# A change to a kernel

A Trainium2 kernel in raw Bass. Each change is traced through the code before it is run; then its result is given, and at the end why.

## The inputs

From the reference program:

~~~python
kernel_name = 'mk_perceiver_d1_seqx_r8_75bda9'
~~~

The reference program's inputs, by name, type and shape:

~~~text
x: float32 [16, 64, 128]
ctx_1024: float32 [16, 1601, 128]
L0_xattn_ln1_g: float32 [128]
L0_xattn_ln1_b: float32 [128]
L0_xattn_ln2_g: float32 [128]
L0_xattn_ln2_b: float32 [128]
L0_xattn_Wq: float32 [128, 1024]
L0_xattn_Wkv: float32 [128, 2048]
L0_xattn_Wo: float32 [1024, 128]
L0_attn_Wq: float32 [256, 128]
L0_attn_Wk: float32 [256, 128]
L0_attn_Wv: float32 [256, 128]
L0_attn_Wo: float32 [128, 256]
L0_attn_lq1: float32 [16, 8]
L0_attn_lk1: float32 [16, 8]
L0_attn_lq2: float32 [16, 8]
L0_attn_lk2: float32 [16, 8]
L0_attn_rms_scale: float32 [16]
L0_ffn_gate_w: float32 [8, 128]
L0_ffn_gate_b: float32 [8]
L0_ffn_expert_w: float32 [8, 128, 128]
L0_ffn_expert_b: float32 [8, 128]
~~~

## The kernel

This version passes the check below. Parts that the changes do not touch are left out, as marked.

~~~python
import concourse.bass as bass
from concourse import mybir
from contextlib import ExitStack
F32 = mybir.dt.float32
F16 = mybir.dt.float16
BF16 = mybir.dt.bfloat16
ALU = mybir.AluOpType
ACT = mybir.ActivationFunctionType
AX = mybir.AxisListType
B, NQ, D = 16, 64, 128
NCTX = 1601
H, DH = 16, 64
COLS = H * NQ
FULL = NCTX // 128
REST = NCTX - FULL * 128
TILES = FULL + 1
UNITS = TILES + 1
LAT = TILES
HALF = COLS // 2
# ... lines 20 to 25 left out
TB = 8
# ... lines 27 to 31 left out
    def plus(self, d):
        return Turn(self.off + d, self.i, self.step)
    def times(self, per, add=0):
# ... lines 35 to 38 left out
    def __init__(self, sem, per=1):
        self.sem, self.per = sem, per
    def upto(self, turn, k=0):
        return turn.times(self.per, k + 1)
MAXIMA = 32
# ... lines 44 to 74 left out
def perceiver(nc, x, ctx_in, ln1_g, ln1_b, ln2_g, ln2_b, Wq, Wkv, Wo, aWq, aWk, aWv, aWo,
              lq1, lk1, lq2, lk2, rms_scale, gate_w, gate_b, expert_w, expert_b, out):
    es = ExitStack()
    with es:
        def sb(name, shape, dt=F32):
            return es.enter_context(nc.sbuf_tensor(name, shape, dt))
        def sem(name, per=1):
            return Signal(es.enter_context(nc.semaphore(name)), per)
        ident = sb("ident", [128, 128])
# ... lines 84 to 87 left out
        rcol = sb("rcol", [128, 8])
# ... lines 89 to 103 left out
        o_sb = part(8192, 2048).rearrange("p (k n) -> p k n", k=2)
# ... lines 105 to 108 left out
        At = part(6144, 1024).rearrange("p (h m) -> p h m", m=64)
        AT = part(7168, 1024).rearrange("p (h n) -> p h n", n=128)
        prod = [part(8192 + 1024 * p, 1024).rearrange("p (e o) -> p e o", o=D) for p in range(2)]
# ... lines 112 to 136 left out
        srow = sb("srow", [1, COLS])
        attnT = sb("attnT", [128, B * NQ])
        st = sb("st", [128, 16, 6])
        sm = sb("sm", [128, 8, 16])
# ... lines 141 to 143 left out
        mhalf = sb("mhalf", [128, 16])
# ... lines 145 to 148 left out
        diag = xres[:].rearrange("p (k j) n -> p k j n", k=2)
        rb = hn[:].rearrange("p t d -> p (t d)")
# ... lines 151 to 169 left out
        o_hi = lT[:].bitcast(F16).rearrange("p (c n) -> p c n", c=2)
        o_lo = ew[:].rearrange("p e o -> p (e o)").bitcast(F16).rearrange("p (c n) -> p c n", c=2)
        eb = sb("eb", [NE, 128])
        S = es.enter_context(nc.psum_tensor("S", [128, 4, 512], F32))
        OA = es.enter_context(nc.psum_tensor("OA", [128, 2, 512], F32))
# ... lines 175 to 197 left out
        rstd_rdy = sem("rstd_rdy")
# ... lines 199 to 209 left out
        oa_free = sem("oa_free")
        pe_item = {k: sem("pe_" + k, n) for k, n in
                   (("q", 4), ("t", 4), ("m", MAXIMA), ("mt", 2), ("sr", 1), ("bc", 2), ("pj", 1))}
        q_hi_done = sem("q_hi_done", 4)
        free = {"q": sem("q_lo_done", 4), "t": sem("t_copied", 4), "m": sem("m_reduced", MAXIMA),
                "mt": sem("m_row", 2), "ol": sem("ol_copied", 2), "sr": sem("recip_done"),
                "bc": sem("rb_copied", 2), "pj": sem("pj_copied", 1)}
        diag_done = sem("diag_done", 2)
        o_normed = sem("o_normed", 2)
        o_hi_done = sem("o_hi_done", 2)
        o_split = sem("o_split", 2)
# ... lines 221 to 227 left out
        srow_done = sem("srow_done")
# ... lines 229 to 233 left out
        def load_raw(sp, turn):
            p = turn.off % 2
            b = turn.times(1)
            first = ctx_in[bass.ds(b, 1), 0:FULL * 128, :] if turn.i is not None else ctx_in[b:b + 1, 0:FULL * 128, :]
            last = ctx_in[bass.ds(b, 1), FULL * 128:NCTX, :] if turn.i is not None else ctx_in[b:b + 1, FULL * 128:NCTX, :]
            sp.dma_start(raw[p][:, 0:FULL, :],
                         first.rearrange("o (p t) d -> p (o t) d", t=FULL)).then_inc(ld_raw[p].sem, 16)
            sp.dma_start(raw[p][0:REST, FULL, :],
                         last.rearrange("o p d -> p (o d)")).then_inc(ld_raw[p].sem, 16)
# ... lines 243 to 250 left out
        def stats_combine(P, n, link, half=0.5, st=st, sm=sm):
            mean_e, var_e, mean_o, var_o = (st[0:P, 0:n, k] for k in (1, 2, 4, 5))
            c = lambda k: sm[0:P, k, 0:n]
            nc.vector.tensor_tensor(c(2), mean_e, mean_o, ALU.subtract)
            nc.vector.tensor_tensor(c(3), var_e, var_o, ALU.add)
            link(nc.vector.tensor_tensor(c(4), mean_e, mean_o, ALU.add))
            nc.vector.tensor_scalar(c(0), c(4), half, None, ALU.mult)
            link(nc.vector.tensor_tensor(c(5), c(2), c(2), ALU.mult))
            link(nc.vector.scalar_tensor_tensor(c(6), c(5), 32.0, c(3), ALU.mult, ALU.add))
            return nc.vector.tensor_scalar(c(7), c(6), 1.0 / D, EPS, ALU.mult, ALU.add)
        def bn(turn, t):
            r = rows_of(t)
            return nc.vector.bn_stats(stc[0:r, t, :], raw[turn.off % 2][0:r, t, :])
        def token_group(t, turn, g):
            if g < 3:
                return t[turn.off % 2][:, 4 * g:4 * g + 4, 1:D]
# ... lines 267 to 272 stand in the diff
        Vb = sb("Vb", [128, 2, 8, 32])
        amx = sb("amx", [128, 4, 4, 2])
        asum = sb("asum", [128, 4, 4, 2])
        arc = sb("arc", [128, 4, 4, 2])
        Ob = sb("Ob", [128, 256])
        Osq = sb("Osq", [128, 256])
        Oc = sb("Oc", [128, 256])
        oms = sb("oms", [128, 3, SH])
        OcT = sb("OcT", [128, 2, 128])
# ... lines 282 to 287 stand in the diff
            "x1t", "x1", "h", "ht", "hcopy",
# ... lines 289 to 295 stand in the diff
        lam_in, lam_exp = sem("lam_in"), sem("lam_exp")
        rms_rdy = sem("rms_rdy")
        LAST = Turn(B - 1)
        def carry(pool, turn, site):
            if turn.i is not None:
# ... lines 301 to 307 stand in the diff
            link(ins)
            stats_combine(128, n, link).then_inc(var_rdy.sem, 1)
            dve.wait_ge(rstd_rdy.sem, turn_no)
            for t in range(n):
                ins = nc.vector.tensor_scalar(hn[:, t, :], xres[:, t, :], sm[:, 0, t:t + 1], sm[:, 1, t:t + 1],
                                              ALU.subtract, ALU.mult)
            return ins
        def small_weights_vector(dve, link):
            dve.wait_ge(ld_a.sem, LD_A)
            for k in range(2):
                ins = nc.vector.tensor_tensor(lp[:, k, :], lv[:, 2 * k, :], lv[:, 2 * k + 1, :], ALU.mult)
            link(ins)
            nc.vector.tensor_reduce(lsum[:], lp[:].rearrange("p k (h d) -> p k h d", d=SD), AX.X, ALU.add)\
              .then_inc(lam_in.sem, 1)
            nc.vector.tensor_scalar(rmsc[:], rmsc[:], 1.0 - 0.8, None, ALU.mult).then_inc(rms_rdy.sem, 1)
# ... lines 323 to 326 left out
        def lambdas_vector(dve, link):
            dve.wait_ge(lam_exp.sem, 1)
            link(nc.vector.tensor_tensor(nlam[:], lexp[:, 1, :], lexp[:, 0, :], ALU.subtract))
            link(nc.vector.tensor_scalar(nlam[:], nlam[:], -0.8, None, ALU.add))
        def small_weights_tensor(pe, g):
# ... lines 332 to 336 left out
            if g < 3:
                for c in range(4):
                    ins = nc.tensor.transpose(w[:, 128 * c:128 * c + 128], wpad[:, g, c, :], ident[:])
            if g == 3:
                for c in range(2):
                    nc.tensor.transpose(w[:, 128 * c:128 * c + 128], wv_sb[:, c, :], ident[:])
                    ins = nc.tensor.transpose(w[:, 256 + 128 * c:384 + 128 * c], woa_sb[:, 128 * c:128 * c + 128],
                                              ident[:])
            if g == 4:
                ins = nc.tensor.transpose(w[:, 0:NE], gw_sb[:], ident[0:NE, 0:NE])
# ... lines 347 to 371 left out
        def wait(eng, name, turn):
            eng.wait_ge(ta[name].sem, ta[name].upto(turn))
        def first(turn):
            return turn.i is None and turn.off == 0
        def more(turn):
            return turn.i is not None or turn.off < TB - 1
        def bc(ap, n):
            return ap.unsqueeze(len(ap.shape)).to_broadcast(list(ap.shape) + [n])
        def tail_vector(dve):
# ... lines 381 to 388 left out
            link(nc.vector.tensor_tensor(xf, S[:, 0:2, :].rearrange("p a n -> p (a n)"), xf, ALU.add))
            layer_norm(dve, link, TB, 3).then_inc(ta["h"].sem, 1)
            def maxima(t):
                wait(dve, "scores", t)
                nc.vector.tensor_reduce(amx[:].rearrange("p g c a -> p (g c a)"),
                                        S[:].rearrange("p g (k m) -> p (g k) m", m=64), AX.X, ALU.max)\
                  .then_inc(ta["max"].sem, 1)
            def shift(t):
                wait(dve, "max", t)
                nc.vector.tensor_tensor(A[:].rearrange("p g c a m -> p (g c a) m"),
                                        S[:].rearrange("p g (k m) -> p (g k) m", m=64),
                                        bc(amx[:].rearrange("p g c a -> p (g c a)"), 64), ALU.subtract)\
                  .then_inc(ta["shifted"].sem, 1)
            def attention(t):
                wait(dve, "exp", t)
                nc.vector.tensor_reduce(asum[:].rearrange("p g c a -> p (g c a)"),
                                        E[:].rearrange("p g c a m -> p (g c a) m"), AX.X, ALU.add)\
                  .then_inc(ta["sums"].sem, 1)
                wait(dve, "sums", t)
                if not first(t):
                    wait(dve, "t2", t.plus(-1))
                nc.vector.reciprocal(arc[:], asum[:]).then_inc(ta["r"].sem, 1)
                wait(dve, "r", t)
                nc.vector.tensor_tensor(arc[:, :, :, 1], arc[:, :, :, 1], nlam[:].rearrange("p (c g) -> p g c", c=4),
                                        ALU.mult).then_inc(ta["r2"].sem, 1)
                nc.vector.tensor_tensor(t1[:], E[:, :, :, 0, :], bc(arc[:, :, :, 0], 64), ALU.mult)\
                  .then_inc(ta["t1"].sem, 1)
                wait(dve, "t1", t)
                wait(dve, "t2", t)
                if not first(t):
                    wait(dve, "at_t", t.plus(-1))
                nc.vector.tensor_tensor(At[:].rearrange("p (c g) m -> p g c m", c=4), t1[:], t2[:], ALU.add)\
                  .then_inc(ta["attn"].sem, 1)
            def mean_squares(t):
                wait(dve, "ob", t)
                nc.vector.tensor_tensor(Osq[:], Ob[:], Ob[:], ALU.mult).then_inc(ta["sq"].sem, 1)
                wait(dve, "sq", t)
                nc.vector.tensor_reduce(oms[:, 0, :], Osq[:].rearrange("p (h d) -> p h d", h=SH), AX.X, ALU.add)\
                  .then_inc(ta["ms"].sem, 1)
                wait(dve, "ms", t)
                nc.vector.tensor_scalar(oms[:, 1, :], oms[:, 0, :], 1.0 / (2 * SD), EPS, ALU.mult, ALU.add)\
                  .then_inc(ta["ms2"].sem, 1)
            def group_norm(t):
                wait(dve, "ms3", t)
                if not first(t):
                    wait(dve, "oct_t", t.plus(-1))
                nc.vector.tensor_tensor(Oc[:].rearrange("p (h d) -> p h d", h=SH),
                                        Ob[:].rearrange("p (h d) -> p h d", h=SH), bc(oms[:, 2, :], 2 * SD),
                                        ALU.mult).then_inc(ta["oc"].sem, 1)
            def residual(t):
                wait(dve, "proj_o", t)
                nc.vector.tensor_tensor(tile_of(xres, t), W[1][:, 256:384], tile_of(xres, t), ALU.add)\
                  .then_inc(ta["x2"].sem, 1)
# ... lines 442 to 457 stand in the diff
            with dve.Fori(0, TB - 3) as i:
                middle(Turn(2, i, 1))
            t = Turn(TB - 1)
            middle(t, following=False)
            residual(t.plus(-1))
            mean_squares(t)
            group_norm(t)
            residual(t)
            wait(dve, "x2", t)
            layer_norm(dve, link, TB, 4).then_inc(ta["h2"].sem, 1)
            L = lambda k: lg[:, k, :, :]
            rk = rank[:].unsqueeze(1).to_broadcast([128, TB, NE])
            wait(dve, "logits", Turn(0))
            link(nc.vector.tensor_tensor(L(0), W[0][:, 0:64].rearrange("p (t e) -> p t e", t=TB),
                                         gbias[:].unsqueeze(1).to_broadcast([128, TB, NE]), ALU.add))
            def largest(src, dst, tmp, mxi, m2i):
                link(nc.vector.tensor_reduce(g1[:, mxi, :], src, AX.X, ALU.max))
                link(nc.vector.tensor_tensor(tmp, src, bc(g1[:, mxi, :], NE), ALU.is_equal))
                link(nc.vector.tensor_tensor(tmp, tmp, rk, ALU.mult))
                link(nc.vector.tensor_reduce(g1[:, m2i, :], tmp, AX.X, ALU.max))
                link(nc.vector.tensor_tensor(dst, tmp, bc(g1[:, m2i, :], NE), ALU.is_equal))
            largest(L(0), L(1), L(2), 0, 1)
            nc.vector.tensor_tensor(L(8), L(0), bc(g1[:, 0, :], NE), ALU.subtract).then_inc(ta["gexp_in"].sem, 1)
            link(nc.vector.scalar_tensor_tensor(L(3), L(1), -3e38, L(0), ALU.mult, ALU.add))
            largest(L(3), L(4), L(2), 2, 1)
            link(nc.vector.tensor_tensor(L(5), L(1), L(4), ALU.add))
            wait(dve, "gexp", Turn(0))
            link(nc.vector.tensor_tensor(L(6), L(9), L(5), ALU.mult))
            link(nc.vector.tensor_reduce(g1[:, 3, :], L(6), AX.X, ALU.add))
            link(nc.vector.reciprocal(g1[:, 2, :], g1[:, 3, :]))
            link(nc.vector.tensor_tensor(L(7), L(6), bc(g1[:, 2, :], NE), ALU.mult))
# ... lines 489 to 499 stand in the diff
                if not first(t):
                    wait(pool, "projv", t.plus(-1))
                src = tile_cols(hT, t).rearrange("p (j n) -> p j n", j=2)
                carry(pool, t, 0 + 0)
                nc.gpsimd.tensor_copy(hTd[:, :, 0, :], src)
                nc.gpsimd.tensor_copy(hTd[:, :, 1, :], src).then_inc(ta["hd"].sem, 1)
            def second_map(t):
                wait(pool, "r2", t)
                nc.gpsimd.tensor_tensor(t2[:], E[:, :, :, 1, :], bc(arc[:, :, :, 1], 64), ALU.mult)\
                  .then_inc(ta["t2"].sem, 1)
            def inverse_rms(t):
                wait(pool, "ms2", t)
                nc.gpsimd.tensor_tensor(oms[:, 2, :], oms[:, 1, :], mhalf[:], ALU.pow).then_inc(ta["ms3"].sem, 1)
# ... lines 513 to 520 left out
            with pool.Fori(0, TB - 2) as i:
                middle(Turn(1, i, 1))
            t = Turn(TB - 1)
            second_map(t)
            inverse_rms(t.plus(-1))
# ... lines 526 to 534 stand in the diff
                    n += 1
                    pool.wait_ge(tail_pool.sem, n)
                pool.wait_ge(ex_b.sem, t + 1)
                nc.gpsimd.tensor_tensor(xb[:, t, :], xb[:, t, :], pr[:, 0, :], ALU.add).then_inc(ex_add.sem, 1)
        def tail_scalar(act):
# ... lines 540 to 546 left out
            def values(t):
                wait(act, "projv", t)
                if first(t):
# ... lines 550 to 552 left out
                nc.scalar.copy(Vb[64:128, :, :, 16:32], v[64:128, :, :, 16:32]).then_inc(ta["vb"].sem, 1)
            def exp(t):
                wait(act, "shifted", t)
                if not first(t):
# ... lines 557 to 564 left out
            def outputs(t):
                wait(act, "pv", t)
                if not first(t):
                    wait(act, "oc", t.plus(-1))
                nc.scalar.copy(Ob[:], W[0][:, 0:256]).then_inc(ta["ob"].sem, 1)
            def columns_out(t):
                wait(act, "oct_t", t)
                nc.scalar.copy(OcT[:].rearrange("p c n -> p (c n)"), W[1][:, 0:256]).then_inc(ta["oct"].sem, 1)
            queries_keys(Turn(0))
            values(Turn(0))
            queries_keys(Turn(1))
# ... lines 576 to 588 stand in the diff
            with act.Fori(0, TB - 3) as i:
                middle(Turn(1, i, 1))
            middle(Turn(TB - 2), next_but_one=False)
            middle(Turn(TB - 1), following=False, next_but_one=False)
            columns_out(Turn(TB - 1))
# ... lines 594 to 599 left out
        def tail_tensor(pe):
            mm = nc.tensor.matmul
            pe.wait_ge(free["pj"].sem, free["pj"].upto(LAST))
            pe.wait_ge(lo_done.sem, lo_done.upto(LAST, LAT))
            for t in range(TB):
                ins = nc.tensor.transpose(S[:, t // 4, 128 * (t % 4):128 * (t % 4) + 128],
                                          attnT[:, 128 * t:128 * t + 128], ident[:])
            ins.then_inc(ta["x1t"].sem, 1)
            wait(pe, "h", Turn(0))
            for t in range(TB):
                ins = nc.tensor.transpose(S[:, 2 + t // 4, 128 * (t % 4):128 * (t % 4) + 128], hn[:, t, :], ident[:])
            ins.then_inc(ta["ht"].sem, 1)
            def project(t):
                if first(t):
                    pe.wait_ge(free["bc"].sem, free["bc"].upto(LAST, 1))
# ... lines 615 to 624 stand in the diff
                ins.then_inc(ta["projqk"].sem, 1)
            def project_values(t):
                wait(pe, "hd", t)
                if first(t):
                    wait(pe, "qk", t)
                for j in range(2):
                    ins = mm(OA[:, 0, 256 * j:256 * j + 256], hTd[:, j, :, :].rearrange("p a n -> p (a n)"), wvaT[:],
                             start=True, stop=True)
                ins.then_inc(ta["projv"].sem, 1)
            def self_scores(t):
                if not first(t):
                    wait(pe, "shifted", t.plus(-1))
                wait(pe, "qk", t)
                for c in range(4):
                    for j in range(2):
                        for g in range(4):
                            r = slice(32 * g, 32 * g + 32)
                            mm(S[64 * j:64 * j + 64, g, 128 * c:128 * c + 128], identb[:, 64 * j:64 * j + 64],
                               mask[:].unsqueeze(1).to_broadcast([128, 2, NQ]), start=True, stop=False)
                            ins = mm(S[64 * j:64 * j + 64, g, 128 * c:128 * c + 128], Qs[r, c, 64 * j:64 * j + 64],
                                     Ks[r, c, j, :, :].rearrange("p a m -> p (a m)"), start=False, stop=True,
                                     tile_position=(32 * g, 64 * j))
# ... lines 647 to 659 stand in the diff
                                 Vb[:, j, h, :], start=True, stop=True)
                ins.then_inc(ta["pv"].sem, 1)
            def transpose_outputs(t):
                wait(pe, "oc", t)
                for c in range(2):
                    ins = nc.tensor.transpose(W[1][:, 128 * c:128 * c + 128], Oc[:, 128 * c:128 * c + 128], ident[:])
                ins.then_inc(ta["oct_t"].sem, 1)
            def project_out(t):
                wait(pe, "oct", t)
                if not first(t):
                    wait(pe, "x2", t.plus(-1))
                for c in range(2):
                    ins = mm(W[1][:, 256:384], OcT[:, c, :], woaT[:, c, :], start=(c == 0), stop=(c == 1))
                ins.then_inc(ta["proj_o"].sem, 1)
            project(Turn(0))
            self_scores(Turn(0))
            project_values(Turn(0))
            project(Turn(1))
            def middle(t, last=True, following=True, next_but_one=True):
# ... lines 679 to 689 stand in the diff
                    project_out(t.plus(-1))
            middle(Turn(0), last=False)
            with pe.Fori(0, TB - 3) as i:
                middle(Turn(1, i, 1))
            middle(Turn(TB - 2), next_but_one=False)
            t = Turn(TB - 1)
            middle(t, following=False, next_but_one=False)
# ... lines 697 to 699 left out
            for t in range(TB):
                ins = nc.tensor.transpose(S[:, t // 4, 128 * (t % 4):128 * (t % 4) + 128], hn[:, t, :], ident[:])
            ins.then_inc(ta["h2t"].sem, 1)
            wait(pe, "h2copy", Turn(0))
            wait(pe, "x2", Turn(TB - 1))
            for t in range(TB):
                ins = mm(W[0][:, NE * t:NE * t + NE], hT[:, 128 * t:128 * t + 128], gwT[:], start=True, stop=True)
            ins.then_inc(ta["logits"].sem, 1)
            def experts(t):
                if t >= 2:
                    pe.wait_ge(ex_prod.sem, t - 1)
                for c in range(2):
                    mm(S[:, 2 * (t % 2) + c, :], hT[:, 128 * t:128 * t + 128],
                       ew[:, 4 * c:4 * c + 4, :].rearrange("p e o -> p (e o)"), start=True, stop=True)
            def expert_bias(t):
                if t >= 2:
                    pe.wait_ge(ex_b.sem, t - 1)
                mm(W[t % 2][:, 0:128], gT[:, 128 * t:128 * t + 128], eb[:], start=True, stop=True)\
                    .then_inc(ex_mm.sem, 1)
# ... lines 719 to 722 left out
            for t in range(TB):
                ins = nc.tensor.transpose(OA[0:NE, t // 4, 128 * (t % 4):128 * (t % 4) + 128], lg[:, 8, t, :], ident[:])
# ... lines 725 to 728 left out
            for t in range(2, TB):
# ... lines 730 to 733 left out
        def _(sp):
            with nc.allow_non_contiguous_dma(reason="columns of gains and biases"):
                for k, v in enumerate((ln1_g, ln1_b, ln2_g, ln2_b)):
                    sp.dma_start(gb[:, k:k + 1], v.rearrange("(p o) -> p o", o=1)).then_inc(ld_gb.sem, 16)
                for k, v in enumerate((ln1_g, ln2_g)):
                    sp.dma_start(g0row[0:1, k, :], v[0:1].rearrange("(o n) -> o n", o=1)).then_inc(ld_gb.sem, 16)
            sp.dma_start(lx[:], x.rearrange("b q d -> q b d")).then_inc(ld_x.sem, 16)
            sp.dma_start(wq_sb[:], Wq).then_inc(ld_w.sem, 16)
            sp.dma_start(wkv_sb[:], Wkv).then_inc(ld_w.sem, 16)
            sp.dma_start(wo_sb[:], Wo.rearrange("(n p) d -> p n d", p=128)).then_inc(ld_w.sem, 16)
            load_raw(sp, Turn(0))
            load_raw(sp, Turn(1))
            sp.wait_ge(padded.sem, 1)
            for j in range(4):
                for kind, wt, r0, r1 in ((0, aWq, 0, 16), (1, aWk, 0, 8), (2, aWk, 8, 16)):
                    src = wt.rearrange("(c j k) d -> j k c d", c=4, j=4)[j, r0:r1]
                    sp.dma_start(wpad[32 * j + r0:32 * j + r1, kind, :, :], src).then_inc(ld_a.sem, 16)
            sp.dma_start(wv_sb[:], aWv.rearrange("(c p) d -> p c d", p=128)).then_inc(ld_a.sem, 16)
            sp.dma_start(woa_sb[:], aWo).then_inc(ld_a.sem, 16)
            for k, v in enumerate((lq1, lk1, lq2, lk2)):
                sp.dma_start(lv[:, k, :], v.rearrange("h (o d) -> o (h d)", o=1).to_broadcast([128, 128]))\
                  .then_inc(ld_a.sem, 16)
            with nc.allow_non_contiguous_dma(reason="one scale per row"):
                for h in range(8):
                    sp.dma_start(rmsc[16 * h:16 * h + 16, :], rms_scale.rearrange("(p o) -> p o", o=1))\
                      .then_inc(ld_a.sem, 16)
            sp.dma_start(gw_sb[:], gate_w).then_inc(ld_a.sem, 16)
            sp.dma_start(gbias[:], gate_b.rearrange("(o e) -> o e", o=1).to_broadcast([128, NE])).then_inc(ld_a.sem, 16)
            sp.dma_start(eb[:], expert_b).then_inc(ld_a.sem, 16)
            with sp.Fori(0, B // 2 - 1) as i:
                for off in (2, 3):
                    n = Turn(off, i)
                    sp.wait_ge(split.sem, split.upto(n.plus(-2), GROUPS - 1))
                    load_raw(sp, n)
            sp.wait_ge(pe_item["bc"].sem, pe_item["bc"].upto(LAST, 1))
            sp.dma_start(xres[:], x.rearrange("(t j) q d -> (j q) t d", j=2)).then_inc(ld_res.sem, 16)
# ... lines 770 to 776 stand in the diff
        def _(dve):
            chain = [0]
            def link(ins):
                chain[0] += 1
                ins.then_inc(dve_link.sem, 1)
                dve.wait_ge(dve_link.sem, chain[0])
            def statistics(turn, u):
# ... lines 784 to 789 left out
                if u == 3:
# ... lines 791 to 796 left out
                    last = stats_combine(128, TILES, step, half=-0.5, st=stc, sm=smc)
                    last.then_inc(stats_ok.sem, 1)
# ... lines 799 to 812 left out
            for k in range(2):
                ins = nc.vector.tensor_scalar(fold[:, k, :], ident[:], gb[:, 2 * k:2 * k + 1], None, ALU.mult)
            link(ins)
            for k in range(2):
                ins = nc.vector.tensor_scalar(fold[0:1, k, :], ones[0:1, :], g0row[0:1, k, :], -1.0, ALU.mult, ALU.mult)
# ... lines 818 to 822 left out
            for rnd in range(2):
                for b in range(B):
                    ins = nc.vector.bn_stats(st[0:NQ, b, :], lx[:, b, :])
                link(ins)
                stats_combine(NQ, B, link).then_inc(var_rdy.sem, 1)
# ... lines 828 to 830 left out
                if rnd == 1:
                    dve.wait_ge(ev_w.sem, FOLDS)
                    nc.vector.tensor_reduce(amax[:, 0:1], wvT[:].rearrange("p n c -> p (n c)"), AX.X, ALU.max,
                                            apply_absolute_value=True)
                    nc.vector.tensor_reduce(amax[:, 1:2], wo_sb[:].rearrange("p n c -> p (n c)"), AX.X, ALU.max,
                                            apply_absolute_value=True).then_inc(amax_rdy.sem, 1)
                dve.wait_ge(rstd_rdy.sem, rnd + 1)
                for b in range(B):
                    ins = nc.vector.tensor_scalar(lx[:, b, :], lx[:, b, :], sm[0:NQ, 0, b:b + 1],
                                                  sm[0:NQ, 1, b:b + 1], ALU.subtract, ALU.mult)
# ... lines 841 to 843 left out
            link(nc.vector.tensor_tensor(wscale[:, 1:2], amax[:, 3:4], amax[:, 4:5], ALU.mult))
            link(nc.vector.tensor_scalar(wscale[:, 1:2], wscale[:, 1:2], 1e-30, DH / WMAX, ALU.max, ALU.mult))
# ... lines 846 to 860 left out
            nc.vector.tensor_tensor(lT_lo[:], lT[:], lT_hi[:], ALU.subtract).then_inc(lat_lo.sem, 1)
# ... lines 862 to 864 left out
            for k in range(2):
                dve.wait_ge(g_hi_rdy.sem, k + 1)
                h = slice(8 * k, 8 * k + 8)
                nc.vector.scalar_tensor_tensor(G_lo[:, h].rearrange("p h c -> p (h c)"),
                                               G[:, h].rearrange("p h c -> p (h c)"), sigma[:, 1:2],
                                               G_hi[:, h].rearrange("p h c -> p (h c)"), ALU.mult, ALU.subtract)\
# ... lines 871 to 873 left out
            nc.vector.tensor_tensor(lk_lo[:], lx[:], lk_hi[:], ALU.subtract).then_inc(lat_lo.sem, 1)
            def queries_low(turn, c):
                dve.wait_ge(q_hi_done.sem, q_hi_done.upto(turn, c))
                cols = slice(c * HALF, (c + 1) * HALF)
                p = turn.off % 2
                nc.vector.tensor_tensor(q_lo[p][:, cols], W[BANK[("q", c)]][:], q_hi[p][:, cols], ALU.subtract)\
                  .then_inc(free["q"].sem, 1)
            def maxima(turn, n):
# ... lines 882 to 886 left out
                nc.vector.tensor_reduce(mx[:, r, c:c + 1], W[BANK[("m", n)]][:, 0:width], AX.X, ALU.max)\
                  .then_inc(free["m"].sem, 1)
                if n == MAXIMA - 1:
                    dve.wait_ge(free["m"].sem, free["m"].upto(turn, n))
                    if not (turn.i is None and turn.off == 0):
                        dve.wait_ge(pe_item["mt"].sem, pe_item["mt"].upto(turn.plus(-1), 1))
                    nc.vector.tensor_reduce(m16[:], mx[:], AX.X, ALU.max, negate=True).then_inc(m16_done.sem, 1)
            def low_part(turn, u):
# ... lines 895 to 897 left out
                nc.vector.tensor_tensor(p_lo[k][0:r, :], src, p_hi[k][0:r, :], ALU.subtract)\
                  .then_inc(lo_done.sem, 1)
            def reciprocals(turn):
                dve.wait_ge(pe_item["sr"].sem, pe_item["sr"].upto(turn))
                nc.vector.reciprocal(rcol[:], W[BANK[("sr", 0)]][:, 0:8]).then_inc(free["sr"].sem, 1)
            def slot(b, prep=True, post=True, stats=True):
                nxt = b.plus(1)
                for u in range(UNITS):
                    if stats:
                        statistics(b.plus(2), u)
                    for kind, k in PLAN[u][0] + PLAN[u][1]:
                        if kind == "q" and prep:
                            queries_low(nxt, k)
                        if kind == "m" and prep:
                            maxima(nxt, k)
                        if kind == "sr" and post:
# ... lines 914 to 918 left out
            for early, late in PLAN:
                for kind, k in early + late:
                    if kind == "q":
                        queries_low(Turn(0), k)
                    if (kind, k) == ("t", 3):
# ... lines 924 to 926 left out
                    if kind == "m":
                        maxima(Turn(0), k)
                        if k in WO_AFTER:
                            h = WO_AFTER[k]
                            dve.wait_ge(ev_w.sem, FOLDS + H + h + 1)
                            nc.vector.scalar_tensor_tensor(WO_lo[:, h, :], wo_banks[h % 4], wscale[:, 0:1],
                                                           WO_hi[:, h, :], ALU.mult, ALU.subtract)\
                              .then_inc(wo_lo_done.sem, 1)
            lambdas_vector(dve, link)
            slot(Turn(0), post=False)
            with dve.Fori(0, B // 2 - 2) as i:
                slot(Turn(1, i))
                slot(Turn(2, i))
# ... lines 940 to 946 stand in the diff
            nc.gpsimd.memset(wpad[:].rearrange("p a b c -> p (a b c)"), 0.0).then_inc(padded.sem, 1)
            nc.gpsimd.memset(sm[:].rearrange("p a b -> p (a b)"), 1.0)
            nc.gpsimd.memset(mhalf[:], -0.5)
            nc.gpsimd.memset(carrier[:], 0.0)
            nc.gpsimd.memset(mask[:], 0.0).then_inc(pool_link.sem, 1)
            nc.gpsimd.memset(ident[:], 0.0).then_inc(pool_link.sem, 1)
            pool.wait_ge(pool_link.sem, 2)
            nc.gpsimd.affine_select(out=ident[:], in_=ident[:], compare_op=ALU.not_equal, fill=1.0, base=0,
                                    pattern=[[-1, 128]], channel_multiplier=1).then_inc(consts.sem, 1)
            pool.wait_ge(consts.sem, 1)
            nc.gpsimd.tensor_copy(identb[:], ident[:])
            nc.gpsimd.tensor_copy(ident16[:], ident[:]).then_inc(consts.sem, 1)
# ... lines 959 to 969 left out
            def inverse_deviation_ctx(turn):
                pool.wait_ge(stats_ok.sem, stats_ok.upto(turn))
                nc.gpsimd.tensor_tensor(smc[:, 1, :], smc[:, 7, :], mhalf[:, 0:TILES], ALU.pow)\
                  .then_inc(rstd_step.sem, 1)
                pool.wait_ge(rstd_step.sem, rstd_step.upto(turn))
                nc.gpsimd.tensor_tensor(smc[:, 2, :], smc[:, 0, :], smc[:, 1, :], ALU.mult)\
                  .then_inc(rstd_ctx.sem, 1)
            def split_tokens(turn):
                for g in range(GROUPS):
                    lo, hi, f = token_group(xk_lo, turn, g), token_group(xk_hi, turn, g), token_group(raw, turn, g)
                    pool.wait_ge(split_hi.sem, split_hi.upto(turn, g))
                    nc.gpsimd.tensor_tensor(lo, f, hi, ALU.subtract).then_inc(split.sem, 1)
# ... lines 982 to 996 left out
            def current_k(turn):
                p = turn.off % 2
                if not (turn.i is None and turn.off < 2):
                    pool.wait_ge(pv_done.sem, pv_done.upto(turn.plus(-2), LAT))
# ... lines 1001 to 1042 stand in the diff
            for k, (c0, c1) in enumerate(((0, 2), (2, 3))):
                pool.wait_ge(amax_rdy.sem, k + 1)
                nc.gpsimd.partition_all_reduce(amax[:, 3 + c0:3 + c1], amax[:, c0:c1], 128, bass.bass_isa.ReduceOp.max)\
                  .then_inc(amax_all.sem, 1)
            pool.wait_ge(lat_lo.sem, 1)
# ... lines 1048 to 1052 left out
            slot(Turn(0), post=False)
            with pool.Fori(0, B // 2 - 2) as i:
                slot(Turn(1, i))
                slot(Turn(2, i))
# ... lines 1057 to 1066 stand in the diff
            for n in range(FOLDS + H):
                act.wait_ge(pe_w.sem, n + 1)
                if n < FOLDS:
                    hp, kind = n // 3, n % 3
                    dst = (wqT[:, hp, :], wkT[:, hp, :], wvT[:, hp, :])[kind]
                    ins = nc.scalar.copy(dst, fold_bank(n)[:, 128:256] if kind == 0 else fold_bank(n))
# ... lines 1073 to 1089 left out
            for k in range(2):
                h = slice(8 * k, 8 * k + 8)
                nc.scalar.activation(G_hi[:, h].rearrange("p h c -> p (h c)"), G[:, h].rearrange("p h c -> p (h c)"),
                                     ACT.Copy, scale=sigma[:, 1:2]).then_inc(g_hi_rdy.sem, 1)
            def reciprocals_out(turn, k):
                act.wait_ge(pe_item["bc"].sem, pe_item["bc"].upto(turn, k))
                nc.scalar.copy(rb[:, k * HALF:(k + 1) * HALF], W[BANK[("bc", k)]][:]).then_inc(free["bc"].sem, 1)
            def outputs_high(turn, k):
                act.wait_ge(o_normed.sem, o_normed.upto(turn, k))
                cols = slice(k * HALF, (k + 1) * HALF)
                nc.scalar.copy(o_hi[:, :, cols], o_sb[:, :, cols]).then_inc(o_hi_done.sem, 1)
            def queries_high(turn, c):
                act.wait_ge(pe_item["q"].sem, pe_item["q"].upto(turn, c))
                p = turn.off % 2
                nc.scalar.copy(q_hi[p][:, c * HALF:(c + 1) * HALF], W[BANK[("q", c)]][:]).then_inc(q_hi_done.sem, 1)
            def transposed(turn, g):
# ... lines 1106 to 1109 left out
                nc.scalar.copy(xT_lo[p][:, 512 * g:512 * g + w], src[:, 512:512 + w]).then_inc(free["t"].sem, 1)
            def shift_row(turn, k):
                act.wait_ge(pe_item["mt"].sem, pe_item["mt"].upto(turn, k))
                nc.scalar.copy(q_hi[turn.off % 2][0:1, k * HALF:(k + 1) * HALF], W[BANK[("mt", k)]][0:1, :])\
                  .then_inc(free["mt"].sem, 1)
# ... lines 1115 to 1122 left out
            def outputs(turn):
                act.wait_ge(pv_done.sem, pv_done.upto(turn, TILES - 1))
                nc.scalar.copy(o_sb[:, 0, :], OA[:].rearrange("p a n -> p (a n)")).then_inc(oa_free.sem, 1)
            def latent_outputs(turn):
                act.wait_ge(pv_done.sem, pv_done.upto(turn, LAT))
                for k in range(2):
                    nc.scalar.copy(o_sb[:, 1, k * HALF:(k + 1) * HALF], W[BANK[("ol", k)]][:])\
                      .then_inc(free["ol"].sem, 1)
            def projected(turn):
# ... lines 1132 to 1134 left out
                nc.scalar.activation(dst, W[BANK[("pj", 0)]][:, 0:NQ], ACT.Copy, scale=wscale[:, 1:2])\
                  .then_inc(free["pj"].sem, 1)
            def side_item(item, nxt, old, prep, post):
                kind, k = item
# ... lines 1139 to 1193 left out
        def _(pe):
            mm = nc.tensor.matmul
            pe.wait_ge(folded.sem, 1)
            pe.wait_ge(ld_w.sem, 48)
            for n in range(FOLDS):
                hp, kind = n // 3, n % 3
# ... lines 1200 to 1205 left out
            for n in range(FOLDS, FOLDS + H):
# ... lines 1207 to 1209 left out
                mm(fold_bank(n), wqT[r, h // 2, :], wkT[r, h // 2, :], start=True, stop=True).then_inc(pe_w.sem, 1)
# ... lines 1211 to 1226 left out
            def bank_free(item, turn):
                bank = BANK[item]
                if bank in last_user:
                    (kind, k), t = last_user[bank]
                    pe.wait_ge(free[kind].sem, free[kind].upto(t, k))
                last_user[bank] = (item, turn)
            def side_item(item, turn):
                kind, k = item
# ... lines 1235 to 1252 left out
                if kind == "m":
# ... lines 1254 to 1256 left out
                    if M_ORDER[k] in ((0, 0), (0, 1), (0, 2), (0, 3)):
                        pe.wait_ge(free["t"].sem, free["t"].upto(turn, c))
# ... lines 1259 to 1270 left out
                if kind == "sr":
                    pe.wait_ge(srow_done.sem, srow_done.upto(turn))
                    for j in range(8):
                        ins = mm(w[:, j:j + 1], srow[:, 128 * j:128 * j + 128], oscale[:], start=True, stop=True)
                if kind == "bc":
                    pe.wait_ge(diag_done.sem, diag_done.upto(turn, k))
                    ins = mm(w[:], ones[:], diag[:, k].rearrange("p j n -> p (j n)"), start=True, stop=True)
                if kind == "pj":
                    pe.wait_ge(o_split.sem, o_split.upto(turn, 1))
# ... lines 1280 to 1286 left out
                ins.then_inc(pe_item[kind].sem, 1)
            def scores(turn, u):
# ... lines 1289 to 1291 left out
                if u == 0:
                    pe.wait_ge(free["mt"].sem, free["mt"].upto(turn, 1))
                    pe.wait_ge(free["q"].sem, free["q"].upto(turn, 3))
# ... lines 1295 to 1298 left out
                cols = [slice(qc + HALF * k, qc + HALF * k + HALF) for k in range(2)]
# ... lines 1300 to 1310 left out
            def weigh(turn, u):
                p, r, kb = turn.off % 2, rows_of(u), pbuf(turn, u)
                pe.wait_ge(lo_done.sem, lo_done.upto(turn, u))
                if u == 0 and not (turn.i is None and turn.off == 0):
                    pe.wait_ge(oa_free.sem, oa_free.upto(turn.plus(-1)))
                if u < LAT:
                    hi, lo, first, last = xk_hi[p][0:r, u, :], xk_lo[p][0:r, u, :], u == 0, u == TILES - 1
                    dst = [OA[:, k, :] for k in range(2)]
                else:
                    pe.wait_ge(curk.sem, curk.upto(turn))
                    hi, lo, first, last = ck_hi[p][:], ck_lo[p][:], True, True
# ... lines 1322 to 1325 left out
                cols = [slice(HALF * k, HALF * k + HALF) for k in range(2)]
# ... lines 1327 to 1391 left out
        args.append(nc.dram_tensor(name, a.shape, mybir.dt.from_np(a.dtype), kind="ExternalInput").ap())
# ... lines 1393 to 1395 left out
~~~

## The check

Each version is built for the chip and then run in the instruction-level simulator with its race detector on. The run must end, and the outputs must be finite and agree with the reference within bounds. A version can fail by a data race, a semaphore race, a deadlock, NaN or inf, wrong values, a read of memory that it has not written, or a refusal by the build. The simulator fills memory that was never written with NaN and refuses most reads of bytes that still belong to an earlier tile.

## Change 1, to the kernel above

~~~diff
--- before.py
+++ after.py
@@ -267,6 +267,29 @@
             return t[turn.off % 2][0:REST, FULL:TILES, 1:D]
         def raw_loaded(turn):
             return (turn.i * 32 if turn.i is not None else 0) + 32 * (turn.off // 2) + 32
+        def denominators(eng, vec, turn):
+            eng.wait_ge(oa_free.sem, oa_free.upto(turn))
+            eng.wait_ge(free["ol"].sem, free["ol"].upto(turn, 1))
+            vec.tensor_tensor(srow[:], o_sb[0:1, 0, :], o_sb[0:1, 1, :], ALU.add).then_inc(srow_done.sem, 1)
+        def diagonals(eng, vec, turn):
+            eng.wait_ge(free["sr"].sem, free["sr"].upto(turn))
+            for k in range(2):
+                vec.tensor_tensor(diag[:, k], ident[:].unsqueeze(1).to_broadcast([128, 4, 128]),
+                                        rcol[:, 4 * k:4 * k + 4].unsqueeze(2).to_broadcast([128, 4, 128]),
+                                        ALU.mult).then_inc(diag_done.sem, 1)
+        def normalise_outputs(eng, vec, turn):
+            for k in range(2):
+                cols = slice(k * HALF, (k + 1) * HALF)
+                eng.wait_ge(free["bc"].sem, free["bc"].upto(turn, k))
+                vec.tensor_tensor(o_sb[:, 0, cols], o_sb[:, 0, cols], rb[:, cols], ALU.mult)
+                vec.tensor_tensor(o_sb[:, 1, cols], o_sb[:, 1, cols], rb[:, cols], ALU.mult)\
+                  .then_inc(o_normed.sem, 1)
+        def outputs_low(eng, vec, turn):
+            for k in range(2):
+                cols = slice(k * HALF, (k + 1) * HALF)
+                eng.wait_ge(o_hi_done.sem, o_hi_done.upto(turn, k))
+                vec.tensor_tensor(o_lo[:, :, cols], o_sb[:, :, cols], o_hi[:, :, cols], ALU.subtract)\
+                  .then_inc(o_split.sem, 1)
         hTd = sb("hTd", [128, 2, 2, 64])
         Qs = sb("Qs", [128, 4, 128])
         Ks = sb("Ks", [128, 4, 2, 2, 64])
@@ -282,6 +305,7 @@
         lg = sb("lg", [128, 10, TB, NE])
         g1 = sb("g1", [128, 4, TB])
         rank = sb("rank", [128, NE])
+        esum = At[:].rearrange("p h m -> p (h m)")[:, 0:D]
         gT = AT[:].rearrange("p h n -> p (h n)")[0:NE, :]
         xb = attnT[:].rearrange("p (t d) -> p t d", d=D)
         ta = {n: sem("ta_" + n) for n in (
@@ -289,7 +313,8 @@
             "hd", "projqk", "projv", "q", "qk", "vb", "scores", "max", "shifted", "exp", "r", "r2",
             "t1", "t2", "sums", "attn", "at_t", "at", "pv", "ob", "sq", "ms", "ms2", "ms3", "oc", "oct_t", "oct", "proj_o",
             "x2", "h2", "h2t", "h2copy", "logits", "gexp_in", "gexp", "gates", "gates_t", "gt")}
-        ex_mm, ex_prod, ex_b, ex_add, ex_out = (sem("ex_" + n) for n in ("mm", "prod", "xb", "add", "out"))
+        ex_mm, ex_prod, ex_b, ex_sum, ex_add, ex_odd, ex_out = (
+            sem("ex_" + n) for n in ("mm", "prod", "xb", "sum", "add", "odd", "out"))
         tail_dve = sem("tail_dve")
         tail_pool = sem("tail_pool")
         wt_t, wt_c = sem("wt_t"), sem("wt_c")
@@ -301,7 +326,8 @@
                 nc.gpsimd.tensor_tensor(carrier[:, site:site + 1], carrier[:, 14:15], carrier[:, 15:16], ALU.mult)
         def inverse_deviation(pool, n):
             pool.wait_ge(var_rdy.sem, n + 1)
-            nc.gpsimd.tensor_tensor(sm[:, 1, :], sm[:, 7, :], mhalf[:], ALU.pow).then_inc(rstd_rdy.sem, 1)
+            w = B if n < 2 else TB
+            nc.gpsimd.tensor_tensor(sm[:, 1, 0:w], sm[:, 7, 0:w], mhalf[:, 0:w], ALU.pow).then_inc(rstd_rdy.sem, 1)
         def layer_norm(dve, link, n, turn_no):
             for t in range(n):
                 ins = nc.vector.bn_stats(st[:, t, :], xres[:, t, :])
@@ -442,16 +468,15 @@
             maxima(Turn(0))
             shift(Turn(0))
             def middle(t, last_but_one=True, last=True, following=True):
+                if last:
+                    mean_squares(t.plus(-1))
+                attention(t)
                 if last_but_one:
                     residual(t.plus(-2))
                 if last:
-                    mean_squares(t.plus(-1))
-                attention(t)
+                    group_norm(t.plus(-1))
                 if following:
                     maxima(t.plus(1))
-                if last:
-                    group_norm(t.plus(-1))
-                if following:
                     shift(t.plus(1))
             middle(Turn(0), last_but_one=False, last=False)
             middle(Turn(1), last_but_one=False)
@@ -489,11 +514,17 @@
             nc.vector.tensor_copy(L(8), L(7)).then_inc(ta["gates"].sem, 1)
             for t in range(TB):
                 dve.wait_ge(ex_mm.sem, t + 1)
-                if t >= 2:
-                    dve.wait_ge(ex_add.sem, t - 1)
+                if t >= 2 and t % 2 == 0:
+                    dve.wait_ge(ex_add.sem, t // 2)
                 nc.vector.tensor_tensor(prod[t % 2][:], S[:, 2 * (t % 2):2 * (t % 2) + 2, :].rearrange(
                     "p a (e o) -> p (a e) o", o=D), bc(lg[:, 7, t, :], D), ALU.mult).then_inc(ex_prod.sem, 1)
                 nc.vector.tensor_tensor(xb[:, t, :], W[t % 2][:, 0:128], xres[:, t, :], ALU.add).then_inc(ex_b.sem, 1)
+                if t % 2 == 1:
+                    dve.wait_ge(ex_prod.sem, t + 1)
+                    nc.vector.tensor_reduce(esum[:], prod[1][:].rearrange("p e o -> p o e"), AX.X, ALU.add)\
+                      .then_inc(ex_sum.sem, 1)
+                    dve.wait_ge(ex_sum.sem, t // 2 + 1)
+                    nc.vector.tensor_tensor(xb[:, t, :], xb[:, t, :], esum[:], ALU.add).then_inc(ex_odd.sem, 1)
         def tail_gpsimd(pool):
             def columns(t):
                 wait(pool, "hcopy", Turn(0))
@@ -526,9 +557,9 @@
             inverse_rms(t)
             inverse_deviation(pool, 3)
             n = 0
-            for t in range(TB):
+            for t in range(0, TB, 2):
                 pool.wait_ge(ex_prod.sem, t + 1)
-                pr = prod[t % 2]
+                pr = prod[0]
                 for m in (4, 2, 1):
                     nc.gpsimd.tensor_tensor(pr[:, 0:m, :], pr[:, 0:m, :], pr[:, m:2 * m, :], ALU.add)\
                       .then_inc(tail_pool.sem, 1)
@@ -576,13 +607,13 @@
             exp(Turn(0))
             def middle(t, last=True, following=True, next_but_one=True):
                 weights(t)
+                if last:
+                    columns_out(t.plus(-1))
                 if following:
                     exp(t.plus(1))
                 outputs(t)
                 if following:
                     values(t.plus(1))
-                if last:
-                    columns_out(t.plus(-1))
                 if next_but_one:
                     queries_keys(t.plus(2))
             middle(Turn(0), last=False)
@@ -615,10 +646,11 @@
                     wait(pe, "hcopy", t)
                 else:
                     wait(pe, "qk", t.plus(-1))
-                    wait(pe, "vb", t.plus(-1))
                     if t.i is not None or t.off >= 2:
                         wait(pe, "ob", t.plus(-2))
                 for kind, dst in ((1, OA[:, 1, :]), (2, W[0][:]), (0, OA[:, 0, :])):
+                    if kind == 0 and not first(t):
+                        wait(pe, "vb", t.plus(-1))
                     for c in range(4):
                         ins = mm(dst[:, 128 * c:128 * c + 128], wpadT[:, kind, c, :], tile_cols(hT, t),
                                  start=True, stop=True)
@@ -647,13 +679,13 @@
                 ins.then_inc(ta["scores"].sem, 1)
             def transpose_attention(t):
                 wait(pe, "attn", t)
+                wait(pe, "vb", t)
                 for h in range(8):
                     ins = nc.tensor.transpose(OA[:, h // 4, 128 * (h % 4):128 * (h % 4) + 128],
                                               At[:, 2 * h:2 * h + 2, :].rearrange("p a m -> p (a m)"), ident[:])
                 ins.then_inc(ta["at_t"].sem, 1)
             def weigh_values(t):
                 wait(pe, "at", t)
-                wait(pe, "vb", t)
                 for j in range(2):
                     for h in range(8):
                         ins = mm(W[0][64 * j:64 * j + 64, 32 * h:32 * h + 32], AT[:, h, 64 * j:64 * j + 64],
@@ -679,11 +711,11 @@
                 if following:
                     self_scores(t.plus(1))
                 transpose_attention(t)
+                if last:
+                    transpose_outputs(t.plus(-1))
                 weigh_values(t)
                 if following:
                     project_values(t.plus(1))
-                if last:
-                    transpose_outputs(t.plus(-1))
                 if next_but_one:
                     project(t.plus(2))
                 if last:
@@ -770,7 +802,8 @@
             sp.wait_ge(free["pj"].sem, free["pj"].upto(LAST))
             sp.dma_start(ew[:], expert_w.rearrange("e d o -> d e o")).then_inc(ld_ew.sem, 16)
             for t in range(TB):
-                sp.wait_ge(ex_add.sem, t + 1)
+                done = ex_odd if t % 2 else ex_add
+                sp.wait_ge(done.sem, t // 2 + 1)
                 sp.dma_start(out[2 * t:2 * t + 2].rearrange("j q d -> (j q) d"), xb[:, t, :]).then_inc(ex_out.sem, 16)
             sp.wait_ge(ex_out.sem, 16 * TB)
         @block.vector
@@ -940,7 +973,11 @@
             slot(Turn(B - 3))
             slot(Turn(B - 2), stats=False)
             slot(Turn(B - 1), prep=False, stats=False)
+            denominators(dve, nc.vector, LAST)
             reciprocals(LAST)
+            diagonals(dve, nc.vector, LAST)
+            normalise_outputs(dve, nc.vector, LAST)
+            outputs_low(dve, nc.vector, LAST)
             tail_vector(dve)
         @block.gpsimd
         def _(pool):
@@ -1001,42 +1038,19 @@
                 carry(pool, turn, 8 + turn.off % 2)
                 nc.gpsimd.tensor_copy(ck_hi[p][:], at_batch(lk_hi, turn))
                 nc.gpsimd.tensor_copy(ck_lo[p][:], at_batch(lk_lo, turn)).then_inc(curk.sem, 1)
-            def denominators(turn):
-                pool.wait_ge(oa_free.sem, oa_free.upto(turn))
-                pool.wait_ge(free["ol"].sem, free["ol"].upto(turn, 1))
-                nc.gpsimd.tensor_tensor(srow[:], o_sb[0:1, 0, :], o_sb[0:1, 1, :], ALU.add).then_inc(srow_done.sem, 1)
-            def diagonals(turn):
-                pool.wait_ge(free["sr"].sem, free["sr"].upto(turn))
-                for k in range(2):
-                    nc.gpsimd.tensor_tensor(diag[:, k], ident[:].unsqueeze(1).to_broadcast([128, 4, 128]),
-                                            rcol[:, 4 * k:4 * k + 4].unsqueeze(2).to_broadcast([128, 4, 128]),
-                                            ALU.mult).then_inc(diag_done.sem, 1)
-            def normalise_outputs(turn):
-                for k in range(2):
-                    cols = slice(k * HALF, (k + 1) * HALF)
-                    pool.wait_ge(free["bc"].sem, free["bc"].upto(turn, k))
-                    nc.gpsimd.tensor_tensor(o_sb[:, 0, cols], o_sb[:, 0, cols], rb[:, cols], ALU.mult)
-                    nc.gpsimd.tensor_tensor(o_sb[:, 1, cols], o_sb[:, 1, cols], rb[:, cols], ALU.mult)\
-                      .then_inc(o_normed.sem, 1)
-            def outputs_low(turn):
-                for k in range(2):
-                    cols = slice(k * HALF, (k + 1) * HALF)
-                    pool.wait_ge(o_hi_done.sem, o_hi_done.upto(turn, k))
-                    nc.gpsimd.tensor_tensor(o_lo[:, :, cols], o_sb[:, :, cols], o_hi[:, :, cols], ALU.subtract)\
-                      .then_inc(o_split.sem, 1)
             def slot(b, prep=True, post=True, stats=True):
                 if prep:
                     current_T(b.plus(1))
                     split_tokens(b.plus(1))
                     current_k(b.plus(1))
                 if post:
-                    denominators(b.plus(-1))
+                    denominators(pool, nc.gpsimd, b.plus(-1))
                 if stats:
                     inverse_deviation_ctx(b.plus(2))
                 if post:
-                    diagonals(b.plus(-1))
-                    normalise_outputs(b.plus(-1))
-                    outputs_low(b.plus(-1))
+                    diagonals(pool, nc.gpsimd, b.plus(-1))
+                    normalise_outputs(pool, nc.gpsimd, b.plus(-1))
+                    outputs_low(pool, nc.gpsimd, b.plus(-1))
             inverse_deviation(pool, 0)
             inverse_deviation_ctx(Turn(0))
             inverse_deviation(pool, 1)
@@ -1057,10 +1071,6 @@
             slot(Turn(B - 3))
             slot(Turn(B - 2), stats=False)
             slot(Turn(B - 1), prep=False, stats=False)
-            denominators(LAST)
-            diagonals(LAST)
-            normalise_outputs(LAST)
-            outputs_low(LAST)
             tail_gpsimd(pool)
         @block.scalar
         def _(act):
~~~

### Trace

1. Hunks in order.
- Four helpers (`denominators`, `diagonals`, `normalise_outputs`, `outputs_low`) become shared and take an engine: `srow`, `diag`, `o_sb`, `o_lo`.
- `esum` is a view of `At`, 128 fp32 columns.
- New semaphores `ex_sum` and `ex_odd`.
- `inverse_deviation` uses width w.
- Vector `middle` is reordered.
- The Vector expert loop sums odd t itself.
- The GpSimd expert loop takes even t only, on `prod[0]`.
- Scalar `middle`: `columns_out` moves earlier.
- `project`: the `vb` wait moves to kind 0.
- The `vb` wait moves from `weigh_values` to `transpose_attention`.
- Tensor `middle`: `transpose_outputs` goes before `weigh_values`.
- SP waits on `ex_odd` or `ex_add`.
- The LAST post-processing moves from GpSimd to Vector.

2. Helpers, names and operands. `free`, `oa_free`, `o_sb`, `diag`, `rb`, `o_hi` and `o_lo` are all defined above line 267. The instructions are SBUF-only `tensor_tensor` at partition 0, legal on Vector. GpSimd slots call the same bodies with `nc.gpsimd`, so turns 0 to 14 are unchanged.

3. LAST on Vector, `srow`. Can it overwrite `srow` while the `sr` matmuls of turn 14 read it? Vector ran `reciprocals` for turn 14 in `slot(Turn(B - 1))`, with `dve.wait_ge(pe_item["sr"].sem, ...)`. That orders the reads, and through `srow_done` GpSimd's last increment too.

4. LAST, `diag`. GpSimd used to have `free["bc"]` for turn 14 behind it; Vector never waits on that. Its `diagonals` follows its own `recip_done`, which follows `pe_item["sr"]` for turn 15. The `bc` matmuls of turn 14 precede that item on the Tensor queue, since `srow_done` for 15 needs later work. The Trainium skill (TensorE: Matmul & The Clock Gate) states that matmuls start and end in program order, so those reads have ended. `rcol` is covered by `eng.wait_ge(free["sr"].sem, ...)`.

5. LAST, semaphores now raised by two engines.
- `diag_done`: GpSimd's turn 14 increments were consumed by `bc` of turn 14, before Vector's.
- `o_normed`: consumed by Scalar's `outputs_high` for 14, earlier than `reciprocals_out` for 15, on which Vector waits.
- `o_split`: consumed by `pj` of 14 on Tensor, before `bc` of 15.
No wait can be met by the wrong increment. Scalar's slot order is partly unseen but unchanged.

6. LAST, remaining data. `o_lo` shares bytes with `ew`; the load waits on `free["pj"]` for LAST, after `o_split`. `rb` shares `hn`, now read and later rewritten by Vector, which in between waits on `o_hi_done`, raised by Scalar after its wait on `o_normed`. `xres` is loaded after `pe_item["bc"]` for LAST. The removed GpSimd waits leave `tail_gpsimd` able to start early: could it write something still used? `columns` starts with `wait(pool, "hcopy", ...)` and `inverse_deviation` with `var_rdy`. Some prologue lines there are left out.

7. `inverse_deviation`: n = 0, 1 use 16 columns for B = 16. n = 2, 3 use 8, and `layer_norm` reads `sm[:, 1, t:t + 1]` for t < 8. Nothing past column 7 is consumed.

8. Vector order, t = 2: squares(1), attention(2), residual(0), norm(1), maxima(3), shift(3). Does this form a cycle? squares(1) needs `ob`(1), from Scalar's middle(1). Scalar's middle(1) passes `columns_out(0)`, needing `oct_t`(0), from Tensor's middle(1), needing `oc`(0), from Vector's middle(1) after attention(1). attention(1) needs `exp`(1), from Scalar's middle(0), and `t2`(1) on GpSimd. exp(2) needs `shifted`(2), at the end of Vector's middle(1); its scores need `qk`(2), from Scalar's middle(0). residual(0) needs `proj_o`(0), the end of Tensor's middle(1). Every edge goes back.

9. The same at the ends. t = 1 has no residual. t = 7: squares(6), attention(7), residual(5), norm(6), then residual(6), squares(7), norm(7), residual(7). residual(6) needs `project_out(6)` in Tensor's middle(7), which needs `x2`(5), already raised. The Fori covers turns 2 to 6. No cycle.

10. Bank W[1]. `transpose_outputs(t-1)` now comes earlier; could it write while Vector's residual(t-2) reads columns 256:384 of the same bank? It waits on `oc`(t-1), and Vector's new order puts residual(t-2) before `group_norm(t-1)`. Scalar's `columns_out(t-2)` ended before `project_out(t-2)`, by `wait(pe, "oct", t)`. `columns_out(t-1)` follows `oct_t`(t-1), hence residual(t-2). `project_out(t-1)` waits for `oct`(t-1) and `x2`(t-2). All bank users are serial.

11. Small buffers of the reorder. `Ob`: `outputs(t)` waits on `oc`(t-1), after both reads. `oms[:, 1]` for t is rewritten after norm(t-1) waited `ms3`(t-1). `Oc` waits on `oct_t`(t-2). `OcT` is rewritten after `oct_t`(t-1), which follows `project_out(t-2)` on Tensor.

12. `project(t+2)`: kind 1 writes OA bank 1 before the `vb`(t+1) wait. Who may still read bank 1? Scalar's attention copy ended at `at`(t), waited in `weigh_values(t)`; `qk`(t+1) is waited. `project_values` fills only `OA[:, 0, ...]`, so the pending values copy uses bank 0, which kind 0 enters after `wait(pe, "vb", ...)`. Kind 2 writes W[0] after `ob`(t). The lines forming `v` are partly left out, but its source is bank 0.

13. `transpose_attention(t)` writes both OA banks after `vb`(t), with `qk`(t+1) taken in `self_scores(t+1)`. Can waiting on `vb`(t) hang? Scalar's `values(t)` sits in middle(t-1) and needs `projv`(t), also in Tensor's middle(t-1). For t = 0 both are in the prologues. `weigh_values` follows on the same queue, so it inherits `vb`. In t = 7 W[0] needs `ob`(6): Scalar's `weights(7)` comes after `outputs(6)`, and `at`(7) is waited.

14. Expert loop. t = 0: `prod[0]`, `ex_prod` 1, `ex_b` 1; GpSimd adds, `ex_add` 1. t = 1: `prod[1]`, wait `ex_prod` ≥ 2, reduce, `ex_sum` 1, wait 1, add, `ex_odd` 1. t = 2 waits `ex_add` ≥ 1; t = 6 waits ≥ 3, raised by GpSimd for t = 4. t = 7: `ex_prod` ≥ 8, `ex_sum` 4, `ex_odd` 4. `prod[1]` is rewritten only after the `ex_sum` wait. `xb[:, t, :]` was written before the reduce, whose completion is waited. `tail_pool` counts with n.

15. `esum` shape: `"p e o -> p o e"` reduced over e gives 128 columns, matching `xb[:, t, :]`. Its bytes at 6144 are `At`, last read before `at_t`(7), far behind `proj_o`(7). `gT` starts at 7168 and `prod` at 8192, so neither overlaps.

16. SP: t = 0 waits `ex_add` 1, t = 1 `ex_odd` 1, t = 7 `ex_odd` 4, t = 6 `ex_add` 4. GpSimd raises `ex_add` four times. Eight stores give 128 = 16 * TB. PSUM reuse still follows `ex_prod` and `ex_b`, raised for every t.

17. Weighing. No fault was found. The riskiest new access is `transpose_outputs(t-1)` writing bank W[1] earlier, closed by `wait(pe, "oc", t)` with residual(t-2) placed ahead of `group_norm(t-1)`. Second is Vector's write of `diag` for LAST, closed by `pe_item["sr"]` and Tensor order. The remaining doubt lies in the unprinted prologue lines. The expectation is that the version passes.

Verdict before the run: it passes the check (chance of passing: 88 in 100).

### Result

The version passed the check.

## Why change 1 passed

A near version failed with a data race:

~~~text
PsumBankConflict: PSUM bank conflict (core 0): PE WRITE(OA) and the earlier Activation READ(OA) both use PSUM bank 4, partitions 0-31, and nothing orders them: the earlier instruction is Activation instruction #1142 and engine PE is only synchronized with Activation instructions through #1141.
Prior Instruction I-3094 : ACT TensorCopy wait:S[ta_projv]>=8 out=[dt.float32@Vb_set:[[512, 64], [32, 16], [1, 16]]] in=[dt.float32@OA_set:[[1024, 64], [32, 16], [1, 16]]] 
[cut]
~~~

From that version to this one:

~~~diff
--- before.py
+++ after.py
@@ -680,4 +680,5 @@
             def transpose_attention(t):
                 wait(pe, "attn", t)
+                wait(pe, "vb", t)
                 for h in range(8):
                     ins = nc.tensor.transpose(OA[:, h // 4, 128 * (h % 4):128 * (h % 4) + 128],
@@ -686,5 +687,4 @@
             def weigh_values(t):
                 wait(pe, "at", t)
-                wait(pe, "vb", t)
                 for j in range(2):
                     for h in range(8):
~~~

The easiest break is OA at turn 7. In `middle(Turn(TB - 2), next_but_one=False)` the Tensor queue runs `project_values(7)`, and no `project` follows, so the moved `vb` wait of `project` gives nothing. The next OA writer is `transpose_attention(7)`. Its `attn` wait does not cover `values(7)`: Scalar issues `exp(7)`, `outputs(6)`, then `values(7)`. Vector's `mean_squares(6)` waits `ob` before `attention(7)`, so `attn` reaches only through `outputs(6)`.

The old kernel had cover: `columns_out(5)` came after `values(7)` on Scalar, and `project_out(5)` waited `oct`. The change puts `columns_out` before `exp`, `outputs` and `values`, so `oct` no longer covers `values(7)`. The line that replaces it is `wait(pe, "vb", t)` ahead of the transposes.

For turn 7 the near version has that wait only in `weigh_values`, after the OA writes. Its message names an Activation read of OA with `S[ta_projv]>=8`, which is turn 7, against a PE write of OA, synchronized through #1141 but not #1142. By the code the write is `transpose_attention(7)`, the only OA writer between `project_values(7)` and the `vb` wait in `weigh_values(7)`. That #1141 is `outputs(6)` is likely. The message decides the near case. The PSUM page gives the chip rule: two engines in one bank and quadrant at once collide.

The trace in hindsight. The forecast was right. Step 13 decided it, with "writes both OA banks after `vb`(t)". It tested that wait only for a hang, and did not show that turn 7 has no other cover or that moving `columns_out` removed the old one. Step 17 put the risk at W[1]; the near run shows the OA write at turn 7 as a place one line from failing. Recounted and correct: five loop trips for Vector turns 2 to 6, `ex_add` at least 3 at t = 6, `ex_sum` and `ex_odd` ending at 4, 8 stores giving 128. Steps 4, 5, 6 and 12 lean partly on left-out lines; the result settles those doubts for the simulator only.

To carry over. When a copy is moved earlier on one engine's queue, list the waits that relied on its old place to cover instructions before it, and test the last turn, where skipped calls take their waits with them.
